# A change to a kernel

A Trainium2 kernel in raw Bass. Each change is traced through the code before it is run; then its result is given, and at the end why.

## The inputs

From the reference program:

~~~python
kernel_name = 'mk_decoder_preln_d2_seqx_r4_7cac3d'
~~~

The reference program's inputs, by name, type and shape:

~~~text
x: float32 [2, 1024, 256]
ctx_1024: float32 [2, 77, 256]
fside_BxSxS2_0: float32 [2, 1024, 77]
L0_attn_in_proj_w: float32 [1024, 256]
L0_attn_conv_w: float32 [512, 1, 4]
L0_attn_conv_b: float32 [512]
L0_attn_x_proj_w: float32 [48, 512]
L0_attn_dt_proj_w: float32 [512, 16]
L0_attn_dt_proj_b: float32 [512]
L0_attn_A_log: float32 [512, 16]
L0_attn_D: float32 [512]
L0_attn_out_proj_w: float32 [256, 512]
L0_xattn_Wq: float32 [256, 256]
L0_xattn_bq: float32 [256]
L0_xattn_Wk: float32 [256, 256]
L0_xattn_bk: float32 [256]
L0_xattn_Wv: float32 [256, 256]
L0_xattn_bv: float32 [256]
L0_xattn_Wo: float32 [256, 256]
L0_xattn_bo: float32 [256]
L0_xattn_distance_scaling: float32 []
L0_ffn_wg: float32 [256, 8]
L0_ffn_w1: float32 [8, 256, 1024]
L0_ffn_w2: float32 [8, 1024, 256]
L1_attn_ln1_g: float32 [256]
L1_attn_ln1_b: float32 [256]
L1_attn_ln2_g: float32 [256]
L1_attn_ln2_b: float32 [256]
L1_attn_ln3_g: float32 [256]
L1_attn_ln3_b: float32 [256]
L1_attn_w_pot: float32 [256, 2]
L1_attn_b_pot: float32 [2]
L1_attn_w_bk: float32 [2, 256]
L1_attn_b_bk: float32 [256]
L1_attn_w_qkv: float32 [256, 1536]
L1_attn_b_qkv: float32 [1536]
L1_attn_w_out: float32 [512, 256]
L1_attn_b_out: float32 [256]
L1_attn_w_ff1: float32 [256, 1024]
L1_attn_b_ff1: float32 [1024]
L1_attn_w_ff2: float32 [1024, 256]
L1_attn_b_ff2: float32 [256]
L1_xattn_Wq: float32 [256, 256]
L1_xattn_bq: float32 [256]
L1_xattn_Wk: float32 [256, 256]
L1_xattn_bk: float32 [256]
L1_xattn_Wv: float32 [256, 256]
L1_xattn_bv: float32 [256]
L1_xattn_Wo: float32 [256, 256]
L1_xattn_bo: float32 [256]
L1_ffn_gate_w: float32 [8, 256]
L1_ffn_w1: float32 [8, 1024, 256]
L1_ffn_w2: float32 [8, 256, 1024]
L1_ffn_w3: float32 [8, 1024, 256]
~~~

## The kernel

This version passes the check below. Parts that the changes do not touch are left out, as marked.

~~~python
from contextlib import ExitStack
import concourse.bass as bass
from concourse import mybir
from concourse.bass import ds
ALU = mybir.AluOpType
ACT = mybir.ActivationFunctionType
F32 = mybir.dt.float32
BF16 = mybir.dt.bfloat16
F32R = mybir.dt.float32r
U32 = mybir.dt.uint32
AX_X = mybir.AxisListType.X
P = 128
B, S, D = 2, 1024, 256
T = B * S
NT = T // P
TB = S // P
KD = D // P
# ... lines 18 to 20 left out
        self.eng, self.sem, self.n, self.base, self.k = eng, sem, 0, None, 0
# ... lines 22 to 35 left out
    def enter(self, i, per):
        self.base, self.k, self.per = i * per + self.n, 0, per
    def leave(self, trips):
        assert self.k == self.per, (self.k, self.per)
        self.base, self.n = None, self.n + trips * self.per
class LayerNorm:
    def __init__(self, g, ctx, name, src, dst, dstT, banks, gain=None, bias=None, split=None, stats=None, arrived=None):
        nc = g.nc
        self.g, self.src, self.dst, self.dstT, self.banks = g, src, dst, dstT, banks
        self.gain, self.bias, self.split = gain, bias, split
        sem = g.semaphores(name + "_")
        self.chain, self.var_ready, self.std_ready = sem("chain"), sem("var_ready"), sem("std_ready")
        self.xn_ready, self.tp_ready, self.xt_ready = sem("xn_ready"), sem("tp_ready"), sem("xt_ready")
# ... lines 49 to 51 left out
        sb = lambda n, s: ctx.enter_context(nc.sbuf_tensor(f"{name}_{n}", s, F32))
        self.arrived = arrived
        self.given = stats is not None
        self.stats = stats if self.given else sb("stats", [P, NT, 6])
# ... lines 56 to 59 left out
        ch = Chain(dve, self.chain)
# ... lines 61 to 99 left out
        bank = self.banks[t % len(self.banks)]
# ... lines 101 to 118 left out
        bank = self.banks[t % len(self.banks)]
# ... lines 120 to 129 left out
        self.x_stats = None
# ... lines 131 to 135 left out
    def keep_stats(self, dve, stats, rows, updated, t):
        if t:
            dve.wait_ge(updated, t)
            dve.bn_stats(stats[:, t - 1, :], rows[:, t - 1, :])
# ... lines 140 to 148 left out
    sb = lambda n, s, dt=F32: ctx.enter_context(nc.sbuf_tensor(n, s, dt))
    g.X = sb("X", [P, NT, D])
    g.XTr = same_place(nc, "XTr", [P, KD, T], F32R)
    g.XT = sb("XT", [P, KD, T])
    g.ident = sb("ident", [P, P])
    g.upper = sb("upper", [P, P])
    g.ones = sb("ones", [P, P])
    g.stats = sb("x_stats", [P, NT, 6])
    g.eps = sb("eps", [P, 2])
    g.ps = ctx.enter_context(nc.psum_tensor("ps", [P, 8, 512], F32))
    g.PS = [g.ps[:, i, :] for i in range(8)]
# ... lines 160 to 178 left out
DI, NS, DC, R = 512, 16, 4, 16
# ... lines 180 to 183 left out
TC = W // P
NU = NS * CI
UR, HR, YR, AR, CR = 2, 8, 8, 6, 2
# ... lines 187 to 191 left out
def mamba(g, a):
    nc = g.nc
    PS = g.PS
    with ExitStack() as ctx:
        sb = lambda n, s, dt=F32: ctx.enter_context(nc.sbuf_tensor(n, s, dt))
        sem = g.semaphores("m_")
# ... lines 198 to 206 left out
        XN = sb("m_XN", [P, TC, D])
# ... lines 208 to 215 left out
        BT = sb("BT", [P, 2, TC, NS])
        ZT = sb("ZT", [P, TC, DI])
        GD = sb("GD", [P, TC, CI, P])
        CB = sb("CB", [P, CR, 4, W])
# ... lines 220 to 223 left out
        HL = sb("HL", [P, NS, CI])
# ... lines 225 to 228 left out
        rstd_ready, xn_ready = sem("rstd_ready"), sem("xn_ready")
# ... lines 230 to 247 left out
        with nc.Block() as block:
# ... lines 249 to 443 left out
                def keep_rows(k):
                    act.wait_ge(xp_full, k + 1)
                    if k == 0:
                        act.wait_ge(ones_ready, 1)
                    if k:
                        act.wait_ge(c_saved, 16 * k)
                    act.activation(XP[0:2 * NS + R, :], PS[6][0:2 * NS + R, :], ACT.Copy).then_inc(xp_ready, 1)
# ... lines 451 to 673 left out
            def _(pool):
                ch, sums = Chain(pool, edge_step), Chain(pool, sum_step)
# ... lines 676 to 728 left out
NH, HD, SK = 16, 16, 77
HALF = NH // 2
HW = HALF * SK
# ... lines 732 to 740 stand in the diff
    with ExitStack() as ctx:
        sb = lambda n, s, dt=F32: ctx.enter_context(nc.sbuf_tensor(pre + n, s, dt))
        sem = g.semaphores(pre)
        wq, wk, wv, wo = (sb(n, [P, KD, D]) for n in ("wq", "wk", "wv", "wo"))
        bq, bk = sb("bq", [P, KD]), sb("bk", [P, KD])
        bv, bo = sb("bv", [P, D]), sb("bo", [P, D])
# ... lines 747 to 753 stand in the diff
        PN = sb("PN", [P, 2, NH, SK])
        PT = sb("PT", [P, 2, 2, NCH, P])
        OT = sb("OT", [P, 2, D])
        zeros = sb("zeros", [P, NCH * P])
        if sparse:
            SC = sb("SC", [P, NT, NH, SK])
            Z8 = sb("Z8", [P, NT * NH, 8])
            reset = sb("reset", [P, NT * NH, 8])
            W8, CS = (QT[:, k, :].rearrange("p (r e) -> p r e", e=8) for k in range(2))
            T8 = g.XT[:, 0, :].rearrange("p (r e) -> p r e", e=8)
            rank = sb("rank", [P, 8])
# ... lines 765 to 770 stand in the diff
        else:
            LB = sb("LB", [P, NT, SK])
            scaling = sb("scaling", [P, 2])
            SC = sb("SC", [P, 2, NH, SK])
            mx, sm, rs = sb("mx", [P, 2, NH]), sb("sm", [P, 2, NH]), sb("rs", [P, 2, NH])
# ... lines 776 to 782 stand in the diff
        v_ready, vs_ready, v_stored, vbd_ready = sem("v_ready"), sem("vs_ready"), sem("v_stored"), sem("vbd_ready")
# ... lines 784 to 799 stand in the diff
            return ps[:, bank0:bank0 + 4, 0:HW // 2]
# ... lines 801 to 811 stand in the diff
                        sp.dma_start(VD[b, h].rearrange("(q w) -> q w", w=NCH * P), zeros[:, :]).then_inc(vz, 16)
                sp.wait_ge(vz, 16 * 2 * B)
                sp.wait_ge(vs_ready, B)
                step = SK * P + HD
                for b in range(B):
                    for h in range(2):
                        dst = VD[b, h, 0:HALF * step].rearrange("(h x) -> h x", x=step)[:, 0:SK * P]
                        dst = dst.rearrange("h (s c) -> s h c", c=P)[:, :, 0:HD]
                        sp.dma_start(dst, VS[0:SK, b, h * P:(h + 1) * P].rearrange("s (h d) -> s h d", d=HD)).then_inc(v_stored, 16)
                sp.wait_ge(v_stored, 16 * 2 * B)
# ... lines 822 to 825 left out
            def _(pool):
                pool.memset(zeros[:, :], 0.0).then_inc(hm, 1)
                pool.memset(hmask[:, :], 1.0).then_inc(hm, 1)
                pool.wait_ge(hm, 2)
                pool.affine_select(out=hmask[:, :], in_=hmask[:, :], compare_op=ALU.is_ge, fill=0.0,
                                   base=0, pattern=[[-HD, HALF]], channel_multiplier=1).then_inc(hm, 1)
                pool.wait_ge(hm, 3)
                pool.affine_select(out=hmask[:, :], in_=hmask[:, :], compare_op=ALU.is_ge, fill=0.0,
                                   base=HD - 1, pattern=[[HD, HALF]], channel_multiplier=-1).then_inc(hm, 1)
                if sparse:
                    pool.memset(reset[:, :, :], 1.0).then_inc(hm, 1)
                    pool.iota(rank[:, :], pattern=[[1, 8]], base=1, channel_multiplier=0,
# ... lines 838 to 869 stand in the diff
                    pe.wait_ge(ln.xt_ready, 4 * (j + 1))
                    for f in range(KD):
# ... lines 872 to 874 left out
                        for kd in range(KD):
                            ins = pe.matmul(PS[4 + k % 2][:, :], wq[:, kd, f * P:(f + 1) * P], g.XT[:, kd, j * 512:(j + 1) * 512],
# ... lines 877 to 931 stand in the diff
                        pe.wait_ge(kbd_ready, 2 * B)
                        pe.wait_ge(vs_ready, B)
                        pe.wait_ge(ln.xt_ready, NT)
                        pe.wait_ge(q_used, KD)
# ... lines 936 to 944 stand in the diff
                        if score_bank(i) == score_bank(i - 1):
# ... lines 946 to 986 stand in the diff
                    act.wait_ge(sc_ready, i + 1)
                    act.activation(SC[:, i, :, :].rearrange("p (q h) s -> p q (h s)", q=4), score_view(score_bank(i)),
                                   ACT.Copy).then_inc(sc_copied, 1)
                for j in range(T // 512):
                    for f in range(KD):
                        act.wait_ge(q_ready, KD * j + f + 1)
                        act.activation(QT[:, f, j * 512:(j + 1) * 512], PS[4 + (KD * j + f) % 2][:, :], ACT.Identity,
                                       bias=bq[:, f:f + 1], scale=HD ** -0.5).then_inc(q_used, 1)
                    if sparse:
                        copy_scores(j)
# ... lines 997 to 1045 stand in the diff
                        dve.wait_ge(sc_copied, i + 1)
# ... lines 1047 to 1057 stand in the diff
                        ch.add(dve.tensor_tensor(t8, w8, rank[:, :].unsqueeze(1).to_broadcast([P, n, 8]), ALU.mult))
                        ch.sync()
                        ch(dve.scalar_tensor_tensor(flat(t8), flat(t8), 1.0, flat(cs), ALU.add, ALU.subtract))
                        ch(dve.tensor_scalar(flat(t8), flat(t8), 0.0, None, ALU.is_gt))
                        ch.add(dve.tensor_reduce(cnt[:, R], t8, AX_X, ALU.add))
                        ch.add(dve.tensor_tensor(w8, w8, t8, ALU.mult))
                        ch.sync()
                        ch.add(dve.tensor_reduce(th[:, R], w8, AX_X, ALU.add))
                        ch.add(dve.reciprocal(rcnt[:, R], cnt[:, R]))
                        ch.add(dve.memset(top[:, :], 0.0))
                        ch.sync()
# ... lines 1069 to 1082 stand in the diff
                                    dve.drain()
                                    dve.tensor_scalar(nt_g, nt_d, 0.0, None, ALU.is_gt)
                                    dve.tensor_scalar(nt_d, nt_d, 0.0, None, ALU.max)
                                    dve.drain()
                                    dve.tensor_reduce(nt_c[:, :], nt_g, AX_X, ALU.add)
                                    dve.tensor_reduce(nt_f[:, :], nt_d, AX_X, ALU.add)
                                    dve.drain()
                                    dve.reciprocal(nt_c[:, :], nt_c[:, :])
                                    dve.drain()
                                    dve.scalar_tensor_tensor(nt_f[:, :], nt_f[:, :], -1.0, nt_c[:, :], ALU.add, ALU.mult)
# ... lines 1093 to 1165 stand in the diff
    attention(g, a, "a1_", True)
E = 8
F = 1024
FC = F // P
CAP = T // E
CB = CAP // P
NTE = NT * E
BIG = float(1 << 20)
class Router:
# ... lines 1175 to 1177 left out
        sb = lambda n, s, dt=F32: ctx.enter_context(nc.sbuf_tensor(pre + "r_" + n, s, dt))
        sem = g.semaphores(pre + "r_")
        self.sb = sb
        self.wg = sb("wg", [P, KD, E])
        self.L, self.EX, self.A1, self.A2 = (sb(n, [P, NT, E]) for n in ("L", "EX", "A1", "A2"))
        self.TOT, self.CUM, self.first = (sb(n, [P, E, NT]) for n in ("TOT", "CUM", "first"))
# ... lines 1184 to 1211 left out
    def row(self, x):
# ... lines 1213 to 1228 left out
def ffn0(g, a):
    nc, PS = g.nc, g.PS
    with ExitStack() as ctx:
        sb = lambda n, s, dt=F32: ctx.enter_context(nc.sbuf_tensor("f0_" + n, s, dt))
        sem = g.semaphores("f0_")
        WR = 2
        w1, w2 = sb("w1", [P, WR, KD, F]), sb("w2", [P, WR, FC, D])
        XN = sb("XN", [P, NT, D])
        rt = Router(g, ctx, "f0_")
        gate, low, loc, slot, keep, gk, t1 = (sb(n, [P, NT]) for n in ("gate", "low", "loc", "slot", "keep", "gk", "t1"))
        NB, HALF = E * CB, FC // 2
# ... lines 1240 to 1246 left out
        kept = g.XT[:, :, :].rearrange("p k n -> p (k n)").rearrange("p (b d) -> p b d", d=D)
# ... lines 1248 to 1253 left out
        ln = LayerNorm(g, ctx, "f0_ln", g.X, XN, g.XT, PS[0:4], stats=g.x_stats)
# ... lines 1255 to 1527 left out
    g.x_stats = g.stats
MB = 2 * T // P + E - 1
KEPT = 16
def ffn1(g, a):
    nc, PS = g.nc, g.PS
    I32 = mybir.dt.int32
    with ExitStack() as ctx:
        sb = lambda n, s, dt=F32: ctx.enter_context(nc.sbuf_tensor("f1_" + n, s, dt))
        sem = g.semaphores("f1_")
        WSZ = 2 * KD * F + FC * D
# ... lines 1538 to 1540 left out
        XN = sb("XN", [P, NT, D])
# ... lines 1542 to 1557 left out
        DI = sb("DI", [P, 4, D])
        kept = g.XT[:, :, :].rearrange("p k n -> p (k n)").rearrange("p (b d) -> p b d", d=D)
# ... lines 1560 to 1570 left out
        ln = LayerNorm(g, ctx, "f1_ln", g.X, XN, g.XT, PS[0:4], stats=g.x_stats)
# ... lines 1572 to 1652 left out
                def load(p):
                    if p < 3 * E:
                        pool.dma_start(stage[:, p % 3, :], a[WPARTS[p % 3]][p // 3]).then_inc(w_loaded[p % 3], 16)
# ... lines 1656 to 1804 left out
                def rows(k):
                    act.wait_ge(dtp_ready, k + 1)
                    act.activation(DIT[:, 0, k % 2, :, :], PS[6][:, 0:D].rearrange("p (k n) -> p k n", k=KD), ACT.Copy).then_inc(dit_ready, 1)
# ... lines 1808 to 1969 left out
        g.x_stats = g.stats
class MixerWeights:
    def __init__(self, g, ctx):
        sb = lambda n, s, dt=F32: ctx.enter_context(g.nc.sbuf_tensor("mix_" + n, s, dt))
# ... lines 1974 to 1979 left out
        room = self.QK[:, :, :, :].rearrange("p s f n -> p (s f n)")
# ... lines 1981 to 1994 left out
    for dst, name in names:
        src = a[name]
# ... lines 1997 to 2005 left out
            self.sp = sb("sp", [P, 5, CL + NT])
# ... lines 2007 to 2020 left out
def mixer_core(g, a, Hrow, XN, x, POT, w, halves):
    nc, PS, ps = g.nc, g.PS, g.ps
    NP = PAIRS
    NQ = 2 * PAIRS * P
    with ExitStack() as ctx:
        sb = lambda n, s, dt=F32: ctx.enter_context(nc.sbuf_tensor("h_" + n, s, dt))
        sem = g.semaphores("h_")
# ... lines 2028 to 2051 left out
        CH, Dn, DD, nDi, sp, CT, tm, mx, rc = x.CH, x.Dn, x.DD, x.nDi, x.sp, x.CT, x.tm, x.mx, x.rc
# ... lines 2053 to 2055 left out
        loaded, w_loaded, late_loaded = sem("loaded"), sem("w_loaded"), sem("late_loaded")
        chain, act_chain, pool_chain = sem("chain"), sem("act_chain"), sem("pool_chain")
        var0_ready, std0_ready, var1_ready, std1_ready = sem("var0_ready"), sem("std0_ready"), sem("var1_ready"), sem("std1_ready")
        xn_ready, tp_ready, xt_ready = sem("xn_ready"), sem("tp_ready"), sem("xt_ready")
# ... lines 2060 to 2065 left out
        ones_ready, mm_ready, q_loaded, ia_ready, a0_loaded, aa_ready, b2_loaded, gg_ready, gr_loaded = (
            sem(n) for n in ("ones_ready", "mm_ready", "q_loaded", "ia_ready", "a0_loaded", "aa_ready", "b2_loaded", "gg_ready", "gr_loaded"))
        lc_ready, lb_ready, lc_copied, eb_ready, lag_ready, ks_in, dm_out, dm_ready = (
            sem(n) for n in ("lc_ready", "lb_ready", "lc_copied", "eb_ready", "lag_ready", "ks_in", "dm_out", "dm_ready"))
# ... lines 2070 to 2073 left out
        bo_added, ws_clear = sem("bo_added"), sem("ws_clear")
        qk_ready, qk_used, v_ready, vv_ready = (sem(n) for n in ("qk_ready", "qk_used", "v_ready", "vv_ready"))
        kt_ready, ks_ready, s_ready, pt_ready, qs_ready = (sem(n) for n in ("kt_ready", "ks_ready", "s_ready", "pt_ready", "qs_ready"))
        o_ready, hb_ready, kv_ready, ws_ready, y_ready, y_used, hbl_ready = (
            sem(n) for n in ("o_ready", "hb_ready", "kv_ready", "ws_ready", "y_ready", "y_used", "hbl_ready"))
# ... lines 2079 to 2083 left out
        ALL, W_ALL, U_ALL = 16 * len(names), 16 * len(w.first()), 16 * len(w.second())
# ... lines 2085 to 2266 left out
                def project(t):
                    pe.wait_ge(hbl_ready, t + 1)
                    pe.wait_ge(ks_ready, min(t + 2, NT))
                    if t == NT - 1:
                        pe.wait_ge(y_used, t)
                    for q in range(NP):
                        ins = products(pe, PS[3][:, 0:D], HB[:, 0, t % 2, q, :], HB[:, 1, t % 2, q, :], h_out[:, q, :], l_out[:, q, :],
                                       q == 0, q == NP - 1)
                    ins.then_inc(y_ready, 1)
                def scores(t):
                    r, tt = (t // GT) % 2, t % GT
                    pe.wait_ge(qk_used, 8 * (t // GT + 1))
                    if t >= 1:
                        pe.wait_ge(pt_ready, t)
                    else:
                        pe.wait_ge(f_used, NT)
                    for h in range(2 * NP):
                        q, lo_ = h // 2, HDW * (h % 2)
                        ins = pe.matmul(PS[4 + h % 2][:, q * P:(q + 1) * P], QK[lo_:lo_ + HDW, r, NP + q, tt * P:(tt + 1) * P],
                                        QK[lo_:lo_ + HDW, r, q, tt * P:(tt + 1) * P], start=True, stop=True)
                    ins.then_inc(s_ready, 1)
# ... lines 2288 to 2673 left out
                def add_out(t):
                    dve.wait_ge(bo_added, t + 1)
                    dve.wait_ge(y_ready, t + 1)
                    dve.tensor_tensor(Hrow[:, t, :], Hrow[:, t, :], PS[3][:, 0:D], ALU.add).then_inc(y_used, 1)
                    dve.wait_ge(y_used, t + 1)
                    dve.bn_stats(h_stats[:, t, :], Hrow[:, t, :]).then_inc(stats_ready, 1)
                    dve.wait_ge(stats_ready, t + 1)
                    dve.bn_aggr(mv3[:, t, :], h_stats[:, t, :]).then_inc(var_ready, 1)
# ... lines 2682 to 2707 left out
def gelu_ffn(g, a, Hrow, w, halves):
    nc, PS = g.nc, g.PS
    with ExitStack() as ctx:
        sb = lambda n, s, dt=F32: ctx.enter_context(nc.sbuf_tensor("g_" + n, s, dt))
        sem = g.semaphores("g_")
        bf1, bf2, h1, l1, h2, l2 = w.bf1, w.bf2, w.h1, w.l1, w.h2, w.l2
        hi, lo = halves
        GN = 256
# ... lines 2716 to 2718 left out
        sums = sem("sums")
# ... lines 2720 to 2802 left out
def lay_out(i):
    import numpy as np
    c = np.ascontiguousarray
    def rows(w):
        return c(w.reshape(-1, P, w.shape[1]).transpose(1, 0, 2))
    def cols(v):
        return c(v.reshape(-1, P).T)
    xp = i["L0_attn_x_proj_w"]
    bc = xp[R:]
    d = {
# ... lines 2813 to 2819 left out
        "m_skip": cols(i["L0_attn_D"]),
        "m_A_log": rows(i["L0_attn_A_log"]),
    }
    ctxT = i["ctx_1024"].reshape(B * SK, KD, P).transpose(2, 1, 0)
# ... lines 2824 to 2834 stand in the diff
    d["f0_wg"] = rows(i["L0_ffn_wg"])
    d["f0_w1"], d["f0_w2"] = experts(i["L0_ffn_w1"]), experts(i["L0_ffn_w2"])
    d["f1_wg"] = rows(i["L1_ffn_gate_w"].T)
# ... lines 2838 to 2840 left out
    lay = "L1_attn_"
# ... lines 2842 to 2846 left out
    bq = i[lay + "b_qkv"]
# ... lines 2848 to 2856 left out
def kernel(**inputs):
# ... lines 2858 to 2864 left out
    rows = r.results[0]["out_rows"]
    return np.ascontiguousarray(rows.transpose(1, 0, 2)).reshape(B, S, D)
~~~

## The check

Each version is built for the chip and then run in the instruction-level simulator with its race detector on. The run must end, and the outputs must be finite and agree with the reference within bounds. A version can fail by a data race, a semaphore race, a deadlock, NaN or inf, wrong values, a read of memory that it has not written, or a refusal by the build. The simulator fills memory that was never written with NaN and refuses most reads of bytes that still belong to an earlier tile.

## Change 1, to the kernel above

~~~diff
--- before.py
+++ after.py
@@ -732,9 +732,9 @@
 NCH = -(-HW // P)
 LASTW = HW - (NCH - 1) * P
 NEWTON = 24
-LATE = 3
-TURN = NT // 2 - 2
-OUT = 384
+FIRST = 9
+PW = 2 * SK
+G4 = 4
 def attention(g, a, pre, sparse):
     nc = g.nc
     ps, PS = g.ps, g.PS
@@ -747,7 +747,8 @@
         ctxT = sb("ctxT", [P, KD, B * SK])
         KT = sb("KT", [P, KD, B * SK])
         hmask = sb("hmask", [P, HALF])
-        KBD = sb("KBD", [P, 2, B, HALF, SK])
+        pmask = sb("pmask", [P, 2])
+        KBD = sb("KBD", [P, KD, B, 2, SK])
         VS = sb("VS", [P, B, D])
         VBD = sb("VBD", [P, B, 2, NCH, P])
         QT = sb("QT", [P, KD, T])
@@ -765,6 +766,7 @@
             cnt, rcnt, th = sb("cnt", [P, NT * NH]), sb("rcnt", [P, NT * NH]), sb("th", [P, NT * NH])
             top = sb("top", [P, 2])
             topw, topi = sb("topw", [1, 1]), sb("topi", [1, 1], mybir.dt.int32)
+            told = sb("told", [1, 1])
             nt_d, nt_g = (g.XT[:, k, 0:NH * SK].rearrange("p (h s) -> p h s", h=NH) for k in (1, 0))
             nt_f, nt_c = sb("nt_f", [P, NH]), sb("nt_c", [P, NH])
             XN = SC[:, 0:4, :, :].rearrange("p a h s -> p (a h s)")[:, 0:NT * D].rearrange("p (t d) -> p t d", d=D)
@@ -776,7 +778,9 @@
             xn_room = sb("xn", [P, NT, D])
             XN = xn_room[:, :, :]
         VD = nc.dram_tensor(pre + "values", (B, 2, NCH * P * P), F32).ap()
-        loaded, hm, vz = sem("loaded"), sem("hm"), sem("vz")
+        k_loaded, q_loaded, v_loaded, o_loaded, b_loaded = (
+            sem("k_loaded"), sem("q_loaded"), sem("v_loaded"), sem("o_loaded"), sem("b_loaded"))
+        hm, vz, mask_ready = sem("hm"), sem("vz"), sem("mask_ready")
         ln = LayerNorm(g, ctx, pre + "ln", g.X, XN, g.XT, PS[0:4], stats=g.x_stats)
         bo_added = sem("bo_added")
         k_ready, kt_ready, kbd_ready = sem("k_ready"), sem("kt_ready"), sem("kbd_ready")
@@ -784,16 +788,16 @@
         q_ready, q_used, bq_scaled = sem("q_ready"), sem("q_used"), sem("bq_scaled")
         sc_ready, sc_used, sc_copied = sem("sc_ready"), sem("sc_used"), sem("sc_copied")
         chain, act_chain = sem("chain"), sem("act_chain")
-        sub_ready, e_ready, rs_ready, pn_ready = sem("sub_ready"), sem("e_ready"), sem("rs_ready"), sem("pn_ready")
-        tpa_ready, pta_ready, ot_ready, otc_ready, o_ready, x_ready = (
-            sem("tpa_ready"), sem("pta_ready"), sem("ot_ready"), sem("otc_ready"), sem("o_ready"), sem("x_ready"))
-        top_ready, topt_ready, lb_ready = sem("top_ready"), sem("topt_ready"), sem("lb_ready")
-        names = [(wq[:, :, :], pre + "wq"), (wk[:, :, :], pre + "wk"), (wv[:, :, :], pre + "wv"), (wo[:, :, :], pre + "wo"),
-                 (bq[:, :], pre + "bq"), (bk[:, :], pre + "bk"), (ctxT[:, :, :], "ctxT"),
-                 (bv[:, :], pre + "bv"), (bo[:, :], pre + "bo")]
-        if not sparse:
-            names += [(LB[:, :, :], "dist"), (scaling[:, 0:1], "scaling")]
-        ALL = 16 * len(names)
+        mx_ready, sub_ready, e_ready, rs_ready, pn_ready = (
+            sem("mx_ready"), sem("sub_ready"), sem("e_ready"), sem("rs_ready"), sem("pn_ready"))
+        tpa_ready, pta_ready, ot_ready, otc_ready, o_ready = (
+            sem("tpa_ready"), sem("pta_ready"), sem("ot_ready"), sem("otc_ready"), sem("o_ready"))
+        x_kept, x_ready = sem("x_kept"), sem("x_ready")
+        top_ready, topt_ready, th_ready, lb_ready = sem("top_ready"), sem("topt_ready"), sem("th_ready"), sem("lb_ready")
+        kept = FIRST if sparse else NT
+        groups = ((0, FIRST), (FIRST, NT))
+        def room(i):
+            return 0 if sparse and i % 2 else 4
         def score_bank(i):
             return 4 * (i % 2) if sparse and i >= T // 512 else 0
         def score_view(bank0):
@@ -801,11 +805,23 @@
         with nc.Block() as block:
             @block.sync
             def _(sp):
-                for dst, name in names:
+                def load(dst, name, landed):
                     src = a[name]
                     if dst.shape[0] == P and src.shape[0] == 1:
                         src = src.to_broadcast([P, src.shape[1]])
-                    sp.dma_start(dst, src).then_inc(loaded, 16)
+                    sp.dma_start(dst, src).then_inc(landed, 16)
+                load(wk[:, :, :], pre + "wk", k_loaded)
+                load(ctxT[:, :, :], "ctxT", k_loaded)
+                load(bk[:, :], pre + "bk", k_loaded)
+                load(wv[:, :, :], pre + "wv", v_loaded)
+                load(wq[:, :, :], pre + "wq", q_loaded)
+                load(bq[:, :], pre + "bq", q_loaded)
+                load(bv[:, :], pre + "bv", v_loaded)
+                if not sparse:
+                    load(scaling[:, 0:1], "scaling", b_loaded)
+                    load(LB[:, :, :], "dist", b_loaded)
+                load(wo[:, :, :], pre + "wo", o_loaded)
+                load(bo[:, :], pre + "bo", o_loaded)
                 sp.wait_ge(hm, 1)
                 for b in range(B):
                     for h in range(2):
@@ -838,32 +854,50 @@
                               allow_small_or_imprecise_dtypes=True).then_inc(hm, 1)
                     pool.wait_ge(hm, 6)
                     pool.memset(reset[:, :, 0:1], 0.0).then_inc(hm, 1)
-                pool.wait_ge(loaded, ALL)
-                with pool.Fori(0, NT) as i:
-                    pool.wait_ge(ln.xn_ready, i + 1)
-                    row = g.X[:, ds(i, 1), :].rearrange("p a d -> p (a d)")
-                    pool.tensor_tensor(row, row, bo[:, :], ALU.add).then_inc(bo_added, 1)
-                if not sparse:
-                    with pool.Fori(0, NT // 2) as j:
-                        for u in range(2):
-                            pool.wait_ge(rs_ready, 2 * j + u + 1)
-                            pool.tensor_tensor(PN[:, u, :, :], PN[:, u, :, :],
-                                               rs[:, u, :].unsqueeze(2).to_broadcast([P, NH, SK]),
-                                               ALU.mult).then_inc(pn_ready, 1)
+                pool.wait_ge(o_loaded, 32)
+                pool.wait_ge(ln.xn_ready, NT)
+                for j in range(4):
+                    rows = g.X[:, 4 * j:4 * j + 4, :]
+                    pool.tensor_tensor(rows, rows, bo[:, :].unsqueeze(1).to_broadcast([P, 4, D]), ALU.add).then_inc(bo_added, 1)
+                def subtract(n):
+                    pool.wait_ge(mx_ready, n + 1)
+                    pool.tensor_tensor(SC[:, n % 2, :, :], SC[:, n % 2, :, :],
+                                       mx[:, n % 2, :].unsqueeze(2).to_broadcast([P, NH, SK]), ALU.subtract).then_inc(sub_ready, 1)
+                def scale(n):
+                    pool.wait_ge(rs_ready, n + 1)
+                    pool.tensor_tensor(PN[:, n % 2, :, :], PN[:, n % 2, :, :],
+                                       rs[:, n % 2, :].unsqueeze(2).to_broadcast([P, NH, SK]), ALU.mult).then_inc(pn_ready, 1)
+                if sparse:
+                    for k, (first, last) in enumerate(groups):
+                        pool.wait_ge(th_ready, k + 1)
+                        for i in range(first, last):
+                            if i >= 2:
+                                pool.wait_ge(tpa_ready, 3 * (i - 1))
+                            pool.tensor_tensor(PN[:, i % 2, :, :], SC[:, i, :, :],
+                                               th[:, i * NH:(i + 1) * NH].unsqueeze(2).to_broadcast([P, NH, SK]),
+                                               ALU.subtract).then_inc(pn_ready, 1)
+                else:
+                    for n in range(NT + 1):
+                        if n < NT:
+                            subtract(n)
+                        if n >= 1:
+                            scale(n - 1)
             @block.tensor
             def _(pe):
-                pe.wait_ge(loaded, ALL)
+                pe.wait_ge(k_loaded, 48)
                 for k in range(KD):
                     for kd in range(KD):
                         ins = pe.matmul(PS[4 + k][:, 0:B * SK], wk[:, kd, k * P:(k + 1) * P], ctxT[:, kd, :],
                                         start=(kd == 0), stop=(kd == KD - 1))
                     ins.then_inc(k_ready, 1)
+                pe.wait_ge(v_loaded, 32)
                 for b in range(B):
                     for kd in range(KD):
                         ins = pe.matmul(PS[6 + b][0:SK, 0:D], ctxT[:, kd, b * SK:(b + 1) * SK], wv[:, kd, :],
                                         start=(kd == 0), stop=(kd == KD - 1))
                     ins.then_inc(v_ready, 1)
                 ln.pe(pe)
+                pe.wait_ge(q_loaded, 32)
                 def queries(j):
                     if j == 0:
                         pe.wait_ge(kt_ready, KD)
@@ -877,55 +911,60 @@
                                             start=(kd == 0), stop=(kd == KD - 1))
                         ins.then_inc(q_ready, 1)
                 def scores(i):
-                    for q in range(4):
-                        half, hh = q // 2, q % 2
-                        ins = pe.matmul(PS[q + score_bank(i)][:, 0:HW // 2], QT[:, half, i * P:(i + 1) * P],
-                                        KBD[:, half, i // TB, 4 * hh:4 * hh + 4, :].rearrange("p h s -> p (h s)"),
-                                        start=True, stop=True)
-                    return ins
-                def project(i):
-                    pe.wait_ge(otc_ready, i + 1)
-                    for c in range(2):
-                        for h in range(2):
-                            ins = pe.matmul(PS[2 + c][:, OUT:OUT + P], OT[:, i % 2, h * P:(h + 1) * P], wo[:, h, c * P:(c + 1) * P],
-                                            start=(h == 0), stop=(h == 1))
-                    return ins
-                def round_(n):
-                    if n >= 1:
-                        pe.wait_ge(sc_used, n)
-                    if n < NT:
-                        ins = scores(n)
-                    if n >= 4:
-                        ins = project(n - 4)
+                    bank0 = score_bank(i)
+                    for k in range(KD):
+                        for r in range(G4):
+                            e = slice(32 * r, 32 * r + 32)
+                            ins = pe.matmul(PS[bank0 + r][:, k * PW:(k + 1) * PW], QT[e, k, i * P:(i + 1) * P],
+                                            KBD[e, k, i // TB, :, :].rearrange("p h s -> p (h s)"), start=True, stop=True)
                     ins.then_inc(sc_ready, 1)
                 def transpose_weights(i):
                     pe.wait_ge(pn_ready, i + 1)
                     weights = PN[:, i % 2, :, :].rearrange("p h s -> p (h s)")
+                    before = i - 2 if sparse else i - 1
                     for h in range(2):
-                        if i >= 1:
-                            pe.wait_ge(pta_ready, 3 * (i - 1) + h + 1)
+                        if before >= 0:
+                            pe.wait_ge(pta_ready, 3 * before + h + 1)
                         for m in range(NCH - 1):
-                            ins = pe.transpose(PS[4 + h][:, m * P:(m + 1) * P], weights[:, h * HW + m * P:h * HW + (m + 1) * P],
+                            ins = pe.transpose(PS[room(i) + h][:, m * P:(m + 1) * P], weights[:, h * HW + m * P:h * HW + (m + 1) * P],
                                                g.ident[:, :])
                         ins.then_inc(tpa_ready, 1)
-                    if i >= 1:
-                        pe.wait_ge(pta_ready, 3 * i)
+                    if before >= 0:
+                        pe.wait_ge(pta_ready, 3 * before + 3)
                     for h in range(2):
-                        ins = pe.transpose(PS[6][0:LASTW, h * P:(h + 1) * P], weights[:, (h + 1) * HW - LASTW:(h + 1) * HW],
+                        ins = pe.transpose(PS[room(i) + 2][0:LASTW, h * P:(h + 1) * P], weights[:, (h + 1) * HW - LASTW:(h + 1) * HW],
                                            g.ident[:, :])
                     ins.then_inc(tpa_ready, 1)
                 def weigh_values(i):
                     if i == 0:
                         pe.wait_ge(vbd_ready, 16 * 2 * B)
-                    if i >= 1:
-                        pe.wait_ge(otc_ready, i)
+                    before = i - 2 if sparse else i - 1
+                    if before >= kept:
+                        pe.wait_ge(x_ready, before - kept + 1)
+                    elif before >= 0:
+                        pe.wait_ge(x_kept, before + 1)
                     pe.wait_ge(pta_ready, 3 * (i + 1))
                     for h in range(2):
-                        for m in range(NCH):
-                            w = P if m < NCH - 1 else LASTW
-                            ins = pe.matmul(PS[7][:, h * P:(h + 1) * P], VBD[0:w, i // TB, h, m, :], PT[0:w, i % 2, h, m, :],
-                                            start=(m == 0), stop=(m == NCH - 1))
+                        for step in range(2):
+                            for r in range(G4):
+                                m = r + step
+                                w = P if m < NCH - 1 else LASTW
+                                c = slice(32 * r, 32 * r + 32)
+                                ins = pe.matmul(PS[room(i) + 3][c, h * P:(h + 1) * P], VBD[0:w, i // TB, h, m, c],
+                                                PT[0:w, i % 2, h, m, :], start=(step == 0), stop=(step == 1))
                     ins.then_inc(ot_ready, 1)
+                def project(i):
+                    out = PS[room(i) + 3][:, D:2 * D]
+                    if i == 0:
+                        pe.wait_ge(o_loaded, 32)
+                        pe.wait_ge(bo_added, 4)
+                    if i < kept:
+                        pe.matmul(out, g.ident[:, :], g.X[:, i, :], start=True, stop=False)
+                    pe.wait_ge(otc_ready, i + 1)
+                    for h in range(2):
+                        ins = pe.matmul(out, OT[:, i % 2, h * P:(h + 1) * P], wo[:, h, :],
+                                        start=(h == 0 and i >= kept), stop=(h == 1))
+                    ins.then_inc(o_ready, 1)
                 for j in range(T // 512):
                     queries(j)
                     if j == 0:
@@ -936,9 +975,11 @@
                     if sparse:
                         if j >= 1:
                             pe.wait_ge(sc_copied, j)
-                        scores(j).then_inc(sc_ready, 1)
-                    elif j < 2:
-                        round_(j)
+                        scores(j)
+                    elif j < 3:
+                        if j >= 1:
+                            pe.wait_ge(sc_used, j)
+                        scores(j)
                 pe.wait_ge(q_used, KD * (T // 512))
                 if sparse:
                     for i in range(T // 512, NT):
@@ -946,41 +987,46 @@
                             pe.wait_ge(sc_copied, i)
                         else:
                             pe.wait_ge(sc_copied, i - 1)
-                        scores(i).then_inc(sc_ready, 1)
+                        scores(i)
                     pe.wait_ge(sc_copied, NT)
-                def turn_top(half):
-                    pe.wait_ge(top_ready, half + 1)
-                    pe.transpose(PS[0][0:2, 0:P], top[:, :], g.ident[:, :]).then_inc(topt_ready, 1)
-                for i in range(NT + 2):
-                    if sparse and i == 0:
-                        turn_top(0)
-                    if not sparse:
-                        round_(i + 2)
-                    elif i >= 2:
-                        if i >= 3:
-                            pe.wait_ge(x_ready, i - 2)
-                        project(i - 2).then_inc(o_ready, 1)
-                        if i == TURN:
-                            turn_top(1)
-                    if 1 <= i <= NT:
-                        weigh_values(i - 1)
-                    if i < NT:
-                        transpose_weights(i)
+                    for k, (first, last) in enumerate(groups):
+                        pe.wait_ge(top_ready, k + 1)
+                        pe.transpose(PS[0][0:2, 0:P], top[:, :], g.ident[:, :]).then_inc(topt_ready, 1)
+                        for n in range(first, last + 2):
+                            if n < last:
+                                transpose_weights(n)
+                            if first <= n - 1 < last:
+                                weigh_values(n - 1)
+                            if first <= n - 2 < last:
+                                project(n - 2)
+                else:
+                    for n in range(2, NT + 3):
+                        if n >= 3:
+                            weigh_values(n - 3)
+                        if n + 1 < NT:
+                            pe.wait_ge(sc_used, n + 1)
+                            scores(n + 1)
+                        if n >= 3:
+                            project(n - 3)
+                        if n - 2 < NT:
+                            transpose_weights(n - 2)
             @block.scalar
             def _(act):
                 ln.act_std(act)
-                act.wait_ge(loaded, ALL)
                 ch = Chain(act, act_chain)
+                act.wait_ge(k_loaded, 48)
+                for k in range(KD):
+                    act.wait_ge(k_ready, k + 1)
+                    act.activation(KT[:, k, :], PS[4 + k][:, 0:B * SK], ACT.Identity, bias=bk[:, k:k + 1]).then_inc(kt_ready, 1)
+                act.wait_ge(q_loaded, 32)
+                act.activation(bq[:, :], bq[:, :], ACT.Copy, scale=HD ** -0.5).then_inc(bq_scaled, 1)
                 if not sparse:
+                    act.wait_ge(b_loaded, 32)
                     ch.add(act.activation(LB[:, :, :], LB[:, :, :], ACT.Ln, bias=g.eps[:, 1:2]))
                     ch.add(act.activation(scaling[:, 1:2], scaling[:, 0:1], ACT.Abs))
                     ch.sync()
                     ch(act.mul(scaling[:, 1:2], scaling[:, 1:2], -1.0))
                     act.activation(LB[:, :, :], LB[:, :, :], ACT.Copy, scale=scaling[:, 1:2]).then_inc(lb_ready, 1)
-                act.activation(bq[:, :], bq[:, :], ACT.Copy, scale=HD ** -0.5).then_inc(bq_scaled, 1)
-                for k in range(KD):
-                    act.wait_ge(k_ready, k + 1)
-                    act.activation(KT[:, k, :], PS[4 + k][:, 0:B * SK], ACT.Identity, bias=bk[:, k:k + 1]).then_inc(kt_ready, 1)
                 ln.act_transposed(act)
                 act.wait_ge(bq_scaled, 1)
                 def copy_scores(i):
@@ -997,49 +1043,60 @@
                 if sparse:
                     for i in range(T // 512, NT):
                         copy_scores(i)
-                def out_steps(i, u):
+                def turned(i):
                     fn = ACT.Relu if sparse else ACT.Copy
                     for h in range(2):
                         act.wait_ge(tpa_ready, 3 * i + h + 1)
-                        act.activation(PT[:, u, h, 0:NCH - 1, :], PS[4 + h][:, :].rearrange("p (m n) -> p m n", n=P),
+                        act.activation(PT[:, i % 2, h, 0:NCH - 1, :], PS[room(i) + h][:, :].rearrange("p (m n) -> p m n", n=P),
                                        fn).then_inc(pta_ready, 1)
                     act.wait_ge(tpa_ready, 3 * i + 3)
-                    act.activation(PT[0:LASTW, u, :, NCH - 1, :], PS[6][0:LASTW, 0:2 * P].rearrange("p (h n) -> p h n", h=2),
-                                   fn).then_inc(pta_ready, 1)
-                def exponentials(i, u):
+                    act.activation(PT[0:LASTW, i % 2, :, NCH - 1, :],
+                                   PS[room(i) + 2][0:LASTW, 0:2 * P].rearrange("p (h n) -> p h n", h=2), fn).then_inc(pta_ready, 1)
+                def exponentials(i):
                     act.wait_ge(sub_ready, i + 1)
-                    act.activation(PN[:, u, :, :], SC[:, u, :, :], ACT.Exp).then_inc(e_ready, 1)
-                def outputs(i, u):
+                    act.activation(PN[:, i % 2, :, :], SC[:, i % 2, :, :], ACT.Exp).then_inc(e_ready, 1)
+                def outputs(i):
+                    if i >= 2:
+                        act.wait_ge(o_ready, i - 1)
                     act.wait_ge(ot_ready, i + 1)
-                    act.activation(OT[:, u, :], PS[7][:, 0:D], ACT.Copy).then_inc(otc_ready, 1)
-                if not sparse:
-                    exponentials(0, 0)
-                    exponentials(1, 1)
-                out_steps(0, 0)
-                with act.Fori(0, NT // 2 - 1) as j:
-                    for u in range(2):
-                        i = 2 * j + u
-                        if not sparse:
-                            exponentials(i + 2, u)
-                        outputs(i, u)
-                        out_steps(i + 1, 1 - u)
-                outputs(NT - 2, 0)
-                out_steps(NT - 1, 1)
-                outputs(NT - 1, 1)
+                    act.activation(OT[:, i % 2, :], PS[room(i) + 3][:, 0:D], ACT.Copy).then_inc(otc_ready, 1)
+                def keep_rows(i):
+                    act.wait_ge(o_ready, i + 1)
+                    act.activation(g.X[:, i, :], PS[room(i) + 3][:, D:2 * D], ACT.Copy).then_inc(x_kept, 1)
+                if sparse:
+                    for first, last in groups:
+                        for n in range(first, last + 2):
+                            if n < last:
+                                turned(n)
+                            if first <= n - 1 < last:
+                                outputs(n - 1)
+                            if first <= n - 2 < min(last, kept):
+                                keep_rows(n - 2)
+                else:
+                    for n in range(1, NT + 3):
+                        if n <= NT:
+                            exponentials(n - 1)
+                        if n >= 3:
+                            outputs(n - 3)
+                            keep_rows(n - 3)
+                        if 0 <= n - 2 < NT:
+                            turned(n - 2)
             @block.vector
             def _(dve):
                 ch = Chain(dve, chain)
                 ln.dve(dve)
-                dve.wait_ge(loaded, ALL)
                 dve.wait_ge(hm, 4)
+                dve.tensor_reduce(pmask[:, :], hmask[:, :].rearrange("p (g e) -> p e g", e=2), AX_X, ALU.add).then_inc(mask_ready, 1)
+                dve.wait_ge(v_loaded, 32)
                 for b in range(B):
                     dve.wait_ge(v_ready, b + 1)
                     dve.tensor_tensor(VS[0:SK, b, :], PS[6 + b][0:SK, 0:D], bv[0:SK, :], ALU.add).then_inc(vs_ready, 1)
-                for h in range(2):
+                dve.wait_ge(mask_ready, 1)
+                for h in range(KD):
                     for b in range(B):
                         dve.wait_ge(kt_ready, h + 1)
-                        dve.tensor_tensor(KBD[:, h, b, :, :], KT[:, h, b * SK:(b + 1) * SK].unsqueeze(1).to_broadcast([P, HALF, SK]),
-                                          hmask[:, :].unsqueeze(2).to_broadcast([P, HALF, SK]), ALU.mult).then_inc(kbd_ready, 1)
+                        dve.tensor_tensor(KBD[:, h, b, :, :], KT[:, h, b * SK:(b + 1) * SK].unsqueeze(1).to_broadcast([P, 2, SK]),
+                                          pmask[:, :].unsqueeze(2).to_broadcast([P, 2, SK]), ALU.mult).then_inc(kbd_ready, 1)
                 if sparse:
                     flat = lambda x: x.rearrange("p r e -> p (r e)")
                     def largest(i):
@@ -1047,11 +1104,12 @@
                         for h in range(NH):
                             ins = dve.max(Z8[:, i * NH + h, :], SC[:, i, h, :])
                         ins.then_inc(sc_used, 1)
-                    def thresholds(half):
-                        n = NT * NH // 2
-                        R = slice(half * n, (half + 1) * n)
+                    def thresholds(k):
+                        first, last = groups[k]
+                        n = (last - first) * NH
+                        R = slice(first * NH, last * NH)
                         z8, w8, cs, t8 = Z8[:, R, :], W8[:, R, :], CS[:, R, :], T8[:, R, :]
-                        dve.wait_ge(sc_used, NT // 2 * (half + 1))
+                        dve.wait_ge(sc_used, last)
                         dve.wait_ge(hm, 7)
                         ch(dve.tensor_tensor(w8, z8, z8[:, :, 0:1].to_broadcast([P, n, 8]), ALU.subtract))
                         ch.add(dve.tensor_tensor_scan(flat(cs), flat(reset[:, R, :]), flat(w8), 0.0, ALU.mult, ALU.add))
@@ -1069,14 +1127,15 @@
                         dve.tensor_reduce(top[:, 0:1], cnt[:, R], AX_X, ALU.max).then_inc(top_ready, 1)
                         ch(dve.scalar_tensor_tensor(th[:, R], th[:, R], -1.0, rcnt[:, R], ALU.add, ALU.mult))
                         ch(dve.tensor_tensor(th[:, R], th[:, R], z8[:, :, 0], ALU.add))
-                    def wide_supports(half):
-                        dve.wait_ge(topt_ready, half + 1)
+                    def wide_supports(k):
+                        first, last = groups[k]
+                        dve.wait_ge(topt_ready, k + 1)
                         ch(dve.tensor_reduce(topw[0:1, :], PS[0][0:1, 0:P], AX_X, ALU.max))
                         ch(dve.tensor_copy(topi[0:1, 0:1], topw[0:1, :]))
                         widest = dve.value_load(topi[0:1, 0:1], min_val=0, max_val=8)
                         with dve.If(widest >= 8):
                             with dve.Fori(0, NEWTON) as it:
-                                with dve.Fori(half * NT // 2, (half + 1) * NT // 2) as i:
+                                with dve.Fori(first, last) as i:
                                     thv = th[:, ds(i * NH, NH)]
                                     dve.tensor_tensor(nt_d, SC[:, ds(i, 1), :, :].rearrange("p a h s -> p (a h) s"),
                                                       thv.unsqueeze(2).to_broadcast([P, NH, SK]), ALU.subtract)
@@ -1093,73 +1152,49 @@
                                     dve.drain()
                                     dve.tensor_tensor(thv, thv, nt_f[:, :], ALU.add)
                                     dve.drain()
-                    for i in range(NT // 2):
+                        dve.memset(told[0:1, :], 0.0).then_inc(th_ready, 1)
+                    for i in range(FIRST):
                         largest(i)
                     thresholds(0)
-                    for i in range(NT // 2, NT - LATE):
+                    largest(FIRST)
+                    wide_supports(0)
+                    for i in range(FIRST + 1, NT):
                         largest(i)
-                    wide_supports(0)
-                def add_out(i):
-                    row = g.X[:, ds(i, 1), :].rearrange("p a (c n) -> p (a c) n", n=P)
-                    return dve.tensor_tensor(row, row, ps[:, 2:4, OUT:OUT + P], ALU.add)
-                dve.wait_ge(bo_added, NT)
-                if sparse:
-                    def weights(i):
-                        dve.tensor_tensor(PN[:, i % 2, :, :], SC[:, i, :, :],
-                                          th[:, i * NH:(i + 1) * NH].unsqueeze(2).to_broadcast([P, NH, SK]), ALU.subtract).then_inc(pn_ready, 1)
-                    weights(0)
-                    weights(1)
-                    for i in range(NT):
-                        if i == TURN:
-                            wide_supports(1)
-                        if i + 2 < NT:
-                            dve.wait_ge(tpa_ready, 3 * i + 3)
-                            weights(i + 2)
-                        if i < LATE:
-                            largest(NT - LATE + i)
-                        if i == LATE:
-                            thresholds(1)
+                    thresholds(1)
+                    wide_supports(1)
+                    for i in range(FIRST):
+                        dve.wait_ge(x_kept, i + 1)
+                        dve.bn_stats(g.stats[:, i, :], g.X[:, i, :])
+                    for i in range(FIRST, NT):
                         dve.wait_ge(o_ready, i + 1)
-                        add_out(i).then_inc(x_ready, 1)
-                        g.keep_stats(dve, g.stats, g.X, x_ready, i)
-                    g.keep_stats(dve, g.stats, g.X, x_ready, NT)
+                        dve.tensor_tensor(g.X[:, i, :], g.X[:, i, :], PS[room(i) + 3][:, D:2 * D], ALU.add).then_inc(x_ready, 1)
+                        dve.wait_ge(x_ready, i - FIRST + 1)
+                        dve.bn_stats(g.stats[:, i, :], g.X[:, i, :])
                 else:
                     dve.wait_ge(lb_ready, 1)
-                    def round_(n, u, scores=True, output=True):
+                    def biased(n):
+                        u = n % 2
                         dve.wait_ge(sc_ready, n + 1)
-                        if scores:
-                            for q in range(4):
-                                ins = dve.tensor_tensor(SC[:, u, 4 * q:4 * q + 4, :], PS[q][:, 0:HW // 2].rearrange("p (h s) -> p h s", s=SK),
-                                                        LB[:, ds(n, 1), :].to_broadcast([P, 4, SK]), ALU.add)
-                        if output:
-                            ins = add_out(n - 4)
+                        for q in range(4):
+                            ins = dve.tensor_tensor(SC[:, u, 4 * q:4 * q + 4, :], PS[q][:, 0:HW // 2].rearrange("p (h s) -> p h s", s=SK),
+                                                    LB[:, n, :].unsqueeze(1).to_broadcast([P, 4, SK]), ALU.add)
                         ins.then_inc(sc_used, 1)
-                        if scores:
-                            dve.wait_ge(sc_used, n + 1)
-                            ch(dve.tensor_reduce(mx[:, u, :], SC[:, u, :, :], AX_X, ALU.max))
-                            dve.tensor_tensor(SC[:, u, :, :], SC[:, u, :, :], mx[:, u, :].unsqueeze(2).to_broadcast([P, NH, SK]),
-                                              ALU.subtract).then_inc(sub_ready, 1)
-                    def sums(i, u):
+                        dve.wait_ge(sc_used, n + 1)
+                        dve.tensor_reduce(mx[:, u, :], SC[:, u, :, :], AX_X, ALU.max).then_inc(mx_ready, 1)
+                    def sums(i):
+                        u = i % 2
                         dve.wait_ge(e_ready, i + 1)
                         ch(dve.tensor_reduce(sm[:, u, :], PN[:, u, :, :], AX_X, ALU.add))
                         dve.reciprocal(rs[:, u, :], sm[:, u, :]).then_inc(rs_ready, 1)
-                    round_(0, 0, output=False)
-                    round_(1, 1, output=False)
-                    for i in range(2):
-                        sums(i, i)
-                        round_(i + 2, i, output=False)
-                    with dve.Fori(0, NT // 2 - 2) as j:
-                        ch.enter(j, 4)
-                        for u in range(2):
-                            sums(2 * j + u + 2, u)
-                            round_(2 * j + u + 4, u)
-                    ch.leave(NT // 2 - 2)
-                    for i in range(2):
-                        sums(NT - 2 + i, i)
-                        round_(NT + i, i, scores=False)
-                    round_(NT + 2, 0, scores=False)
-                    round_(NT + 3, 1, scores=False)
-    g.x_stats = g.stats if sparse else None
+                    for n in range(NT + 1):
+                        if n < NT:
+                            biased(n)
+                        if n >= 1:
+                            sums(n - 1)
+                    for i in range(NT):
+                        dve.wait_ge(x_kept, i + 1)
+                        dve.bn_stats(g.stats[:, i, :], g.X[:, i, :])
+    g.x_stats = g.stats
 def xattn0(g, a):
     attention(g, a, "a0_", False)
 def xattn1(g, a):
@@ -2824,11 +2859,13 @@
     d["ctxT"] = c(ctxT)
     d["dist"] = c(i["fside_BxSxS2_0"].reshape(NT, P, SK).transpose(1, 0, 2))
     d["scaling"] = c(i["L0_xattn_distance_scaling"].reshape(1, 1))
+    by_pairs = np.arange(D).reshape(G4, 2, 2, HD).transpose(1, 0, 2, 3).reshape(-1)
     for pre, lay, t in (("a0_", "L0_xattn_", True), ("a1_", "L1_xattn_", False)):
         for n in "qkvo":
             w = i[lay + "W" + n]
-            d[pre + "w" + n] = rows(w.T if t else w)
-        d[pre + "bq"], d[pre + "bk"] = cols(i[lay + "bq"]), cols(i[lay + "bk"])
+            w = w.T if t else w
+            d[pre + "w" + n] = rows(w[:, by_pairs] if n in "qk" else w)
+        d[pre + "bq"], d[pre + "bk"] = cols(i[lay + "bq"][by_pairs]), cols(i[lay + "bk"][by_pairs])
         d[pre + "bv"], d[pre + "bo"] = c(i[lay + "bv"][None]), c(i[lay + "bo"][None])
     def experts(w):
         return c(w.reshape(E, -1, P, w.shape[2]).transpose(0, 2, 1, 3))
~~~

### Trace

1. Hunks in order.
- Constants: `FIRST = 9`, `PW = 154`, `G4 = 4` replace `LATE`, `TURN`, `OUT`.
- `pmask` [P,2] added; `KBD` becomes [P,KD,B,2,SK]; `told` [1,1] added.
- `loaded` splits into `k_loaded`, `q_loaded`, `v_loaded`, `o_loaded`, `b_loaded`; new `mask_ready`, `mx_ready`, `x_kept`, `th_ready`; `kept`, `groups`, `room(i)`.
- Sync: loads per semaphore.
- Pool: `bo` added four tiles at a time; `subtract`, `scale` and the sparse threshold subtraction run here.
- PE: row-tiled `scores`, column-tiled `weigh_values`, `project` into `PS[room(i)+3][:, D:2*D]` seeded by an identity matmul; new loop orders.
- Act: `turned`, `outputs`, `keep_rows`, reordered prologue.
- DVE: `pmask`, `KBD`, grouped thresholds, `biased`, `sums`, `bn_stats`; `g.x_stats = g.stats` always.
- Host: `by_pairs` permutes columns of wq, wk, bq, bk.

2. Load semaphores. Increments of 16 per DMA:
- `k_loaded`: wk, ctxT, bk, total 48. PE and Act wait 48, the full count.
- `q_loaded`: wq, bq, total 32. PE and Act wait 32.
- `b_loaded`: scaling, LB, total 32. Act waits 32.
- `o_loaded`: wo, bo, total 32. Pool and `project(0)` wait 32.
- `v_loaded`: `load(wv..., v_loaded)` and `load(bv..., v_loaded)`, total 32. PE has `pe.wait_ge(v_loaded, 32)`, DVE has `dve.wait_ge(v_loaded, 32)`.
Is any wait at a partial count? The Trainium skill, "DMA: Bandwidth & Descriptors", warns that two DMAs on one semaphore can fill each other's count; every wait here asks for the whole sum, so only all data landed meets it. ctxT for the V matmuls is covered by the earlier wait on 48 in PE's queue.

3. Layout. `by_pairs`: the original index is (r, k, e, d) with head 4r+2k+e; after the transpose, block k holds partitions 32r+16e+d. `scores` writes bank `bank0+r`, columns k·154 onward, as (e, s): head position 2k+e within bank r, so head 4r+2k+e, which matches `score_view` with 308 columns per bank. `hmask[p, g]` is 1 for p//16 = g; `"p (g e) -> p e g"` sums over g and gives parity of p//16, the e of the partition. Each row tile has its own bank, so different row tiles do not access the same bank at the same time, which the Trainium skill, "PSUM — Partial Sum Buffer", rules out. Row 96 is a listed tile position. `pmask` is ordered by `hm >= 4` and `mask_ready`.

4. `weigh_values`. HW = 616, NCH = 5, LASTW = 104. Column group r holds heads 2r, 2r+1, flat rows 154r to 154r+153: r=0 chunks 0,1; r=1 rows 154–307, chunks 1,2; r=2 rows 308–461, chunks 2,3; r=3 rows 462–615, chunks 3,4. `m = r + step` covers each. The four groups sit in different quadrants, so their start flags do not clear one another. For h=1 the start clears bits of finished h=0 data, which stays readable.

5. Bank room+3 in `project`. The identity matmul writes columns 256:512 before `pe.wait_ge(otc_ready, i + 1)`:
`if i < kept: pe.matmul(out, g.ident[:, :], g.X[:, i, :], start=True, stop=False)` comes first, and `pe.wait_ge(otc_ready, i + 1)` after it.
Act's `outputs(i)` waits `ot_ready >= i+1` and reads `PS[room(i) + 3][:, 0:D]`, then increments `otc_ready`.
Run the dense layer (`a0_`, room 4, bank 7, kept 16). PE at n=3: `weigh_values(0)` increments `ot_ready` to 1; `pe.wait_ge(sc_used, 4)`; `scores(4)`; `project(0)` waits `o_loaded`, `bo_added >= 4`, then writes bank 7 columns 256:512. Act at n=3: `exponentials(2)`, then `outputs(0)` reads bank 7 columns 0:256.
Does anything order the seed matmul with that read? `sc_used >= 4` comes from DVE `biased(3)`, which follows `sums(1)` on DVE, which waits `e_ready >= 2`, Act's `exponentials(1)` at n=2. That precedes `outputs(0)`, so it gives no order after the read. In the other direction Act waits only `ot_ready >= 1`, incremented before the seed matmul. Neither access is ordered before the other. The bytes are disjoint, but the same skill page states that two engines on one bank and quadrant collide even at disjoint columns. Both accesses span all 128 partitions. This is an unordered PE write and Act read of bank 7, on the first trip.
Middle trip n=10: `project(7)` after `sc_used >= 11`, from `biased(10)`, after `sums(8)`, after `exponentials(8)` at Act n=9; `outputs(7)` is at Act n=10, later. Unordered again. Last trip n=18: no `sc_used` wait at all, so `project(15)` races `outputs(15)`.

6. Other uses of that bank. `weigh_values(i)` waits `x_kept >= before+1`, so `keep_rows(i-1)` has finished reading. `keep_rows` waits `o_ready`. Accumulation: seed with start, then two matmuls without; no other start lands in bank 7 between them in PE order. The sparse layer has the same unordered pair for i < 9, in banks 7 and 3: the only newer wait is `pta_ready` in `transpose_weights(n)` and `weigh_values(n-1)`; `weigh_values(1)` waits `pta_ready >= 6`, `turned(1)` at Act n=1, which comes before `outputs(0)`. Unordered there too.

7. Earlier places in the dense layer. SC slot reuse: `biased(2)` writes slot 0 after `sums(0)` waited `e_ready >= 1`, so the exponential has read it; `mx` slot 0 likewise, since the exponential waited `sub_ready`. PN slot reuse: `exponentials(2)` at Act n=3 overwrites slot 0 after `turned(0)` waited `tpa_ready >= 3`; that wait holds Act's queue, and closes it. `rs` slot 0 is rewritten in `sums(2)` after `e_ready >= 3`, hence after the transposes, which waited `pn_ready >= 1`. `transpose_weights(0)` into banks 4 and 5 follows `q_used >= 8`; bank 6 and 7 V results were read before `vs_ready >= B`. Pool's add to X waits `ln.xn_ready >= NT`; the LayerNorm lines are left out.

8. Deadlock in the dense loop. PE issues scores 0–2, then at n=2 waits `sc_used >= 3` (`biased(2)`, needing `sums(0)`, `exponentials(0)`, `subtract(0)`): all available. `transpose_weights(0)` needs `scale(0)`, after `subtract(1)` and `rs_ready >= 1`: available. Act n=3 `exponentials(2)` needs `subtract(2)`, `mx_ready >= 3`: available. `keep_rows(0)` needs `project(0)`, behind `sc_used >= 4`, which needs `e_ready >= 2`, already given. No cycle.

9. Sparse remainder, briefly. `th_ready` rides on a memset that follows either a synced `ch(...)` write or a `drain()`. `turn` into `PS[0]` for group 1 follows `weigh_values(8)`, which waited `pta_ready >= 27`, past `turned(7)`. `transpose_weights(9)` rewrites bank 0 after `pn_ready >= 10`, behind `th_ready >= 2`, behind the read of `topw`. The final `bn_stats` carry no increment; their consumer lies after the block end, which is not printed in detail. These come after step 5 in any case.

10. Weighing. Semaphore counts, layout and tiling close. The seed matmul of `project` and the read in `outputs` share a bank and all quadrants with no ordering on any schedule, first at tile 0 of the dense attention. A detector that tracks banks should flag it; one that tracked only bytes would not, which leaves some room for a pass. The forecast is a data race by PSUM bank conflict.

Verdict before the run: it fails with a data race (chance of passing: 14 in 100).

### Result

The version failed with a data race.

~~~text
PsumBankConflict: PSUM bank conflict (core 0): Activation READ(ps) and the earlier PE WRITE(ps) both use PSUM bank 7, partitions 0-31, and nothing orders them: the earlier instruction is PE instruction #2571 and engine Activation is only synchronized with PE instructions through #2562.
Prior Instruction I-7487 :  PE Matmult wait:S[a0_bo_added]>=4 out=[dt.float32@ps_set+3840:[[4096, 128], [1, 256]]] in=[dt.float32@X_set:[[4096, 128], [1, 256]], dt.float32@ident_set:[[128, 128], [1, 128]]] start_tensor_calc=True stop_tensor_calc=False tile_size=(128, 128) tile_position=(0, 0) 
Current Instruction I-8210 : ACT Activation wait:S[a0_ot_ready]>=1 out=[dt.float32@a0_OT_set:[[512, 128], [1, 256]]] in=[dt.float32@ps_set+3584:[[4096, 128], [1, 256]], 0, 1, 0] func=ActivationFunctionType.Copy  update:S[a0_otc_ready]++1
~~~

## Trying a fix

Step 5 found this fault. The PE Matmult I-7487, PE #2571, waiting `a0_bo_added` >= 4, is the seed of `project(0)`. The Activation I-8210, waiting `a0_ot_ready` >= 1, is `outputs(0)` reading PSUM bank 7 and ordered only through PE #2562.

~~~diff
--- before.py
+++ after.py
@@ -959,7 +959,7 @@
                         pe.wait_ge(o_loaded, 32)
                         pe.wait_ge(bo_added, 4)
+                    pe.wait_ge(otc_ready, i + 1)
                     if i < kept:
                         pe.matmul(out, g.ident[:, :], g.X[:, i, :], start=True, stop=False)
-                    pe.wait_ge(otc_ready, i + 1)
                     for h in range(2):
                         ins = pe.matmul(out, OT[:, i % 2, h * P:(h + 1) * P], wo[:, h, :],
~~~

With `otc_ready >= i + 1` ahead of the seed, every PE write in `project(i)` follows the read in `outputs(i)`, in both layers. No wait or count is added, and `outputs(i)` never needs `project(i)`, only `o_ready >= i - 1`, so no cycle arises. `x_kept` or `x_ready` guards the bank's next `weigh_values`. The remaining risk is a second fault in the sparse layer or later, which the stopped run did not reach. Chance of passing: 85 in 100.

The patched version passed the check.

The run confirms that the moved wait removes the bank conflict and that no other fault shows in the simulator; the patched version was not run on a chip. It cures the fault and keeps the seed and the shared bank, giving up only an overlap of the seed with Act's copy. "only `o_ready >= i - 1`" holds for the count that `project` raises: `outputs(i)` also waits `ot_ready >= i + 1`, which `weigh_values(i)` gives before `project(i)`. Both layers share the mended `project`, so no other place needs it.

## Why change 1 failed

The deciding rule is in the Trainium skill, "PSUM — Partial Sum Buffer": two engines on one bank and quadrant collide even at disjoint columns. Before the change, the old `project` wrote banks 2 and 3 while Act read bank 7, and its `pe.wait_ge(otc_ready, i + 1)` stood before every matmul.

A chip would be harmed when the two overlap: the page states a `PSUM_COLLISION` error with status 1004 and mostly wrong data for colliding readers (not run).

The trace in hindsight. The forecast of the trace was right, and step 5 decided it. Step 6 is false in part. It says the sparse layer has the unordered pair for every i < 9, in banks 7 and 3. For tiles 1 to 7, `weigh_values(i + 1)` stands before `project(i)` and waits `x_kept >= i`, which `keep_rows(i - 1)` gives after `outputs(i)` in Act's queue, so those seeds already follow the read. Only tiles 0 and 8, both in bank 7, are unordered there.

The result settles the doubt in step 10: for two engines' accesses to PSUM, as here, the detector goes by bank and quadrant, not only by bytes. The sparse instances at tiles 0 and 8 were not run to a failure; the patched version orders them by the same moved wait. Step 7 rested on left-out LayerNorm lines for `ln.xn_ready`, and step 9 on the left-out block end for the final `bn_stats`; the patched version keeps both, and the simulator raised no objection.

To carry over. When a change packs a second result into free columns of a PSUM bank that another engine reads, check that each new matmul into that bank, a seeding matmul included, is ordered against that read wherever the two share a quadrant. Either a wait on the read's completion stands before the matmul, or the reader waits for the matmul's completion. Disjoint columns give no protection.
